# A change to a kernel

A Trainium2 kernel in Tile for eight cores. Each change is traced through the code before it is run; then its result is given, and at the end why.

## The inputs

From the reference program:

~~~python
kernel_name = 'mk_adaln_d1_jaxref_r4_916952'
~~~

The reference program's inputs, by name, type and shape, before any split over the cores:

~~~text
L0_attn_x: bfloat16 [2, 2048, 256]
L0_attn_ln1_w: bfloat16 [256]
L0_attn_ln1_b: bfloat16 [256]
L0_attn_q_w: bfloat16 [64, 256]
L0_attn_q_b: bfloat16 [64]
L0_attn_k_w: bfloat16 [64, 256]
L0_attn_k_b: bfloat16 [64]
L0_attn_v_w: bfloat16 [256, 256]
L0_attn_v_b: bfloat16 [256]
L0_attn_o_w: bfloat16 [256, 256]
L0_attn_o_b: bfloat16 [256]
L0_attn_ln2_w: bfloat16 [256]
L0_attn_ln2_b: bfloat16 [256]
L0_attn_f1_w: bfloat16 [1024, 256]
L0_attn_f1_b: bfloat16 [1024]
L0_attn_f2_w: bfloat16 [256, 1024]
L0_attn_f2_b: bfloat16 [256]
L0_ffn_gate_w: bfloat16 [8, 256]
L0_ffn_w1: bfloat16 [8, 1024, 256]
L0_ffn_b1: bfloat16 [8, 1024]
L0_ffn_w2: bfloat16 [8, 256, 1024]
L0_ffn_b2: bfloat16 [8, 256]
L0_c: bfloat16 [2, 256]
L0_wmod: bfloat16 [256, 1536]
~~~

## The kernel

This version passes the check below.

~~~python
from contextlib import ExitStack
from concourse import bass, mybir
from concourse.libnrt import PhysicalAddress, get_dma_mask_from_physical, logical_to_physical_core_id
BF = mybir.dt.bfloat16
F16 = mybir.dt.float16
F32 = mybir.dt.float32
I32 = mybir.dt.int32
U32 = mybir.dt.uint32
ALU = mybir.AluOpType
ACT = mybir.ActivationFunctionType
ENG = mybir.EngineType
ALL = ("core_a", "core_b", "hbm")
SHARE = {
    "w1n": ("raw", 4), "f1n": ("raw", 4), "ys": ("raw", 4), "f2n": ("raw", 4), "w2n": ("raw", 4),
    "cT0": ("raw", 4), "cT1": ("raw", 4),
    "ho": ("ho", 1), "pre": ("ho", 1), "h": ("xe", 2), "x": ("xe", 2), "xe": ("xe", 2), "x1": ("x1", 1), "xf": ("x1", 1),
    "fw": ("hs", 2), "hs": ("hs", 2), "w1T": ("pe", 2), "w2T": ("pe", 2), "pe": ("pe", 2),
    "wmod": ("wy", 1), "cmp0": ("wy", 1), "cmp1": ("xb", 1),
    "n0": ("n", 2), "hn": ("n", 2), "hn2": ("n", 2), "n3": ("n", 2),
    "xnT": ("xnT", 1), "x2T": ("xnT", 1), "eqk": ("eqk", 1), "posr": ("eqk", 1),
}
def input_shard_spec():
    return {
        "L0_attn_x": ("core_a", ("core_b", "hbm"), None),
        "L0_c": ("core_a", None),
        "L0_ffn_w1": (ALL, None, None),
        "L0_ffn_w2": (ALL, None, None),
    }
def kernel(tc, ins, outs):
    nc = tc.nc
    V, S, G, T = nc.vector, nc.scalar, nc.gpsimd, nc.tensor
    out = outs[0]
    def a(n):
        return ins["L0_attn_" + n]
    def f(n):
        return ins["L0_ffn_" + n]
    with tc.sbuf_pool(name="sb", bufs=1) as sb, tc.psum_pool(name="ps", bufs=1) as pp, ExitStack() as es:
        def tl(shape, dt, name, bufs=1):
            tag, bufs = SHARE.get(name, (name, bufs))
            return sb.tile(shape, dt, name=name, tag=tag, bufs=bufs)
        def pt(shape, dt, name, tag="ps", bufs=5):
            return pp.tile(shape, dt, name=name, tag=tag, bufs=bufs)
        kvall = tl([64, 8, 260], BF, "kvall")
        w1all = [tl([128, 8, 1024], BF, f"w1all{k}") for k in range(2)]
        w2all = tl([128, 8, 2048], BF, "w2all")
        oall = [tl([128, 8, 256], BF, f"oall{i}") for i in range(4)]
        cc = es.enter_context(
            tc.collective(
                replica_groups=[list(range(8))],
                shared_outs=[t[:] for t in [kvall, *w1all, w2all, *oall]],
                sems=7,
            )
        )
        es.enter_context(tc.manual_schedule(engines={ENG.PE, ENG.DVE, ENG.Activation, ENG.Pool}))
        ones = tl([128, 256], BF, "ones")
        V.memset(ones[:], 1.0)
        idb = tl([128, 128], BF, "idb")
        G.affine_select(out=idb[:], in_=ones[:, 0:128], pattern=[[-1, 128]], compare_op=ALU.is_equal, fill=0.0, base=0, channel_multiplier=1)
        eps = tl([128, 1], F32, "eps")
        V.memset(eps[:], 1e-5)
        one = tl([128, 1], F32, "one")
        V.memset(one[:], 1.0)
        warm = tl([128, 1], F32, "warm")
        S.activation(warm[:], eps[:], ACT.Tanh)
        neg1 = tl([128, 1], F32, "neg1")
        V.memset(neg1[:], -1.0)
        va6 = tl([6, 128], BF, "va6")
        qkb = tl([128, 128], BF, "qkb")
        V.memset(qkb[:], 0.0)
        V.memset(qkb[32:33, :], 1.0)
        vbo = tl([128, 256], BF, "vbo")
        V.memset(vbo[:], 0.0)
        vr = tl([128, 128], BF, "vr")
        V.memset(vr[:], 0.0)
        yls = [tl([128, 2, 1024], BF, f"yl{j}") for j in range(2)]
        V.memset(yls[0][:], 0.0)
        crow = tl([2, 128], BF, "crow")
        x = tl([128, 4, 256], BF, "x")
        xv = a("x")[0].rearrange("(i p) d -> p i d", p=128)
        wmod = tl([128, 2, 1536], BF, "wmod")
        wm = ins["L0_wmod"].rearrange("(k p) f -> p k f", p=128)
        qkn = tl([128, 256], BF, "qkn")
        wvn = tl([128, 2, 256], BF, "wvn")
        won = tl([128, 2, 256], BF, "won")
        w1n = tl([128, 8, 256], BF, "w1n")
        f1n = tl([128, 8, 256], BF, "f1n")
        f2n = tl([128, 2, 1024], BF, "f2n")
        w2n = tl([128, 2, 1024], BF, "w2n")
        ob = tl([128, 2, 256], BF, "ob")
        gwn = tl([8, 256], BF, "gwn")
        L = nc.sync.dma_start
        L(out=x[:, 0:2, :], in_=xv[:, 0:2, :])
        L(out=crow[:], in_=ins["L0_c"][:, :].rearrange("o (k p) -> (o k) p", p=128))
        L(out=x[:, 2:4, :], in_=xv[:, 2:4, :])
        L(out=wmod[:, :, 0:512], in_=wm[:, :, 0:512])
        L(out=w1n[:], in_=f("w1")[0].rearrange("(h p) d -> p h d", p=128))
        L(out=qkn[0:64, :], in_=a("q_w")[:, :])
        L(out=qkn[64:128, :], in_=a("k_w")[:, :])
        L(out=won[:], in_=a("o_w").rearrange("(k p) d -> p k d", p=128))
        L(out=wvn[:], in_=a("v_w").rearrange("(k p) d -> p k d", p=128))
        L(out=wmod[:, :, 512:1536], in_=wm[:, :, 512:1536])
        L(out=f1n[:], in_=a("f1_w").rearrange("(h p) d -> p h d", p=128))
        L(out=w2n[:], in_=f("w2")[0].rearrange("(k p) h -> p k h", p=128))
        L(out=f2n[:], in_=a("f2_w").rearrange("(k p) h -> p k h", p=128))
        def vec(dst, lo, n, src):
            G.dma_start(out=dst[lo : lo + n, :], in_=src.rearrange("(k p) -> k p", p=128))
        vec(va6, 0, 2, a("ln1_w"))
        vec(va6, 2, 2, a("ln1_b"))
        vec(va6, 4, 2, a("v_b"))
        G.dma_start(out=gwn[:], in_=f("gate_w")[:, :])
        G.dma_start(out=qkb[0:1, 0:64], in_=a("q_b").rearrange("(o p) -> o p", o=1))
        G.dma_start(out=qkb[0:1, 64:128], in_=a("k_b").rearrange("(o p) -> o p", o=1))
        G.dma_start(out=ob[:, 0, :], in_=a("o_b").rearrange("(o p) -> o p", o=1).to_broadcast([128, 256]))
        G.dma_start(out=ob[:, 1, :], in_=a("f2_b").rearrange("(o p) -> o p", o=1).to_broadcast([128, 256]))
        vec(vr, 88, 2, a("ln2_w"))
        vec(vr, 90, 2, a("ln2_b"))
        vec(vr, 92, 8, a("f1_b"))
        G.dma_start(out=vr[0:64, :], in_=f("b1").rearrange("e (h p) -> (e h) p", p=128))
        G.dma_start(out=vr[64:80, :], in_=f("b2").rearrange("e (h p) -> (e h) p", p=128))
        va = tl([128, 4, 260], BF, "va")
        G.memset(va[:, :, 256:260], 1.0)
        kv = tl([64, 260], BF, "kv")
        G.memset(kv[:, 256:260], 0.0)
        onesf = tl([128, 128], F32, "onesf")
        G.memset(onesf[:], 1.0)
        negm = tl([128, 128], F32, "negm")
        G.memset(negm[:], -1.0 / 256)
        idf = tl([128, 128], F32, "idf")
        G.affine_select(out=idf[:], in_=onesf[:], pattern=[[-1, 128]], compare_op=ALU.is_equal, fill=0.0, base=0, channel_multiplier=1)
        mask = tl([128, 3, 128], BF, "mask")
        G.memset(mask[:, 1, :], 1.0)
        for j in (0, 2):
            G.affine_select(out=mask[:, j, :], in_=ones[:, 0:128], pattern=[[1, 128]], compare_op=ALU.is_ge, fill=0.0, base=0, channel_multiplier=-1)
        pid = G.partition_id()
        wtab = tl([128, 8, 4], F32, "wtab")
        G.memset(wtab[:], 0.0)
        for p in (1, 2, 3, 5, 6, 7):
            G.memset(wtab[:, p, 0 : p % 4], 1.0)
        wsel = tl([128, 4], F32, "wsel")
        G.tensor_copy(wsel[:], wtab[:, bass.ds(pid, 1), :].rearrange("p o r -> p (o r)"))
        ust = tl([128, 128], BF, "ust")
        def stats(src, tiles, name):
            n = len(tiles)
            st = tl([128, n, 6], F32, name + "st")
            mv = tl([128, n, 2], F32, name + "mv")
            for j, i in enumerate(tiles):
                V.bn_stats(st[:, j, :], src[:, i, :])
            for j in range(n):
                V.bn_aggr(mv[:, j, :], st[:, j, :])
            return mv
        def rstd_sqrt(mv, name):
            n = mv.shape[1]
            sd = tl([128, n], F32, name + "sd")
            S.activation(sd[:], mv[:, :, 1], ACT.Sqrt, bias=eps[:])
            return recip(sd, name), sd
        def recip(sd, name):
            r = tl([128, sd.shape[1]], F32, name + "r")
            V.reciprocal(out=r[:], in_=sd[:])
            return r
        def rstd_newton(E, mv, name):
            n = mv.shape[1]
            v = tl([128, n], F32, name + "v")
            E.tensor_scalar(out=v[:], in0=mv[:, :, 1], scalar1=1e-5, scalar2=None, op0=ALU.add)
            y = tl([128, n], F32, name + "y0")
            E.tensor_scalar(out=y[:].bitcast(I32), in0=v[:].bitcast(I32), scalar1=-0.5, scalar2=float(0x5F3759DF), op0=ALU.mult, op1=ALU.add)
            for it in range(2):
                s = tl([128, n], F32, f"{name}s{it}")
                E.tensor_tensor(out=s[:], in0=y[:], in1=y[:], op=ALU.mult)
                c = tl([128, n], F32, f"{name}c{it}")
                y2 = tl([128, n], F32, f"{name}y{it + 1}")
                if E is V:
                    E.scalar_tensor_tensor(out=c[:], in0=s[:], scalar=-0.5, in1=v[:], op0=ALU.mult, op1=ALU.mult)
                    E.scalar_tensor_tensor(out=y2[:], in0=c[:], scalar=1.5, in1=y[:], op0=ALU.add, op1=ALU.mult)
                else:
                    E.tensor_tensor(out=c[:], in0=s[:], in1=v[:], op=ALU.mult)
                    E.tensor_scalar(out=c[:], in0=c[:], scalar1=-0.5, scalar2=1.5, op0=ALU.mult, op1=ALU.add)
                    E.tensor_tensor(out=y2[:], in0=c[:], in1=y[:], op=ALU.mult)
                y = y2
            return y
        def send(dst, src, s):
            cc.remote_dma_broadcast_einops(dst, src, remote_sem=cc.sems[s], repeat="R p f -> S p R f")
        def gt(shape, dt, name):
            return pt(shape, dt, name, tag="gp", bufs=3)
        def warm_pe(n, dep=None, tag="gp"):
            p = pt([128, 256], F32, "wp", tag=tag, bufs={"gp": 3, "ps": 5}[tag])
            d = ones[:, 0:128] if dep is None else dep
            for _ in range(n):
                T.matmul(p[0 : d.shape[1], :], d, ones[:], start=True, stop=True)
        def evac(E, dst, src):
            (E.copy if E is S else E.tensor_copy)(dst, src)
        def trans1q(E, src, dst, k, q):
            p = gt([128, 512], BF, "tp")
            for t in range(4):
                T.transpose(p[:, t * 128 : t * 128 + 128], src[:, q * 4 + t, k * 128 : k * 128 + 128], idb[:])
            evac(E, dst[:, q * 512 : q * 512 + 512], p[:])
        def trans2q(E, src, dst, q):
            p = gt([128, 2, 256], BF, "tp")
            for t in range(2):
                for k in range(2):
                    c = (q * 2 + t) * 128
                    T.transpose(p[:, t, k * 128 : k * 128 + 128], src[:, k, c : c + 128], idb[:])
            evac(E, dst[:, q * 512 : q * 512 + 512], p[:].rearrange("p t d -> p (t d)"))
        def norm1(E, src, dst, i, mv, j, r, nm=None):
            if E is S:
                S.activation(dst[:, i, :], src[:, i, :], ACT.Identity, bias=nm[:], scale=r[:, j : j + 1])
            else:
                V.tensor_scalar(out=dst[:, i, :], in0=src[:, i, :], scalar1=mv[:, j, 0:1], scalar2=r[:, j : j + 1], op0=ALU.subtract, op1=ALU.mult)
        def negmean(mv, j, r, name):
            nm = tl([128, 1], F32, name)
            V.scalar_tensor_tensor(out=nm[:], in0=mv[:, j, 0:1], scalar=-1.0, in1=r[:, j : j + 1], op0=ALU.mult, op1=ALU.mult)
            return nm
        def bc(t, n=2):
            return t.unsqueeze(1).to_broadcast([128, n, 256])
        A, B = (0, 1), (2, 3)
        hA, hB = slice(0, 2), slice(2, 4)
        cp = pt([128, 2], BF, "cp")
        T.transpose(cp[:], crow[:], idb[0:2, 0:2])
        kv0 = T.partition_id() // 4 * 4
        th = tl([128, 2], F32, "th")
        S.activation(th[:], cp[:], ACT.Tanh, scale=0.5)
        S.activation(warm[:], th[:, 0:1], ACT.Sqrt, scale=0.0)
        mv0A = stats(x, A, "l0A")
        ch = tl([128, 2], F32, "ch")
        V.tensor_scalar(out=ch[:], in0=cp[:], scalar1=0.5, scalar2=None, op0=ALU.mult)
        scc = tl([128, 2], BF, "scc")
        V.scalar_tensor_tensor(out=scc[:], in0=th[:], scalar=1.0, in1=ch[:], op0=ALU.add, op1=ALU.mult)
        warm_pe(3)
        mp = pt([128, 512], F32, "mp")
        for k in range(2):
            T.matmul(mp[:], scc[:, k : k + 1].to_broadcast([128, 128]), wmod[:, k, 0:512], start=(k == 0), stop=(k == 1))
        warm_pe(3)
        mv0B = stats(x, B, "l0B")
        r0A, _ = rstd_sqrt(mv0A, "l0A")
        n0 = tl([128, 4, 256], BF, "n0")
        norm1(V, x, n0, 0, mv0A, 0, r0A)
        norm1(V, x, n0, 1, mv0A, 1, r0A)
        r0B, _ = rstd_sqrt(mv0B, "l0B")
        norm1(V, x, n0, 2, mv0B, 0, r0B)
        sa = tl([128, 256], BF, "sa")
        ca1 = tl([128, 256], BF, "ca1")
        S.activation(ca1[:], mp[:, 256:512], ACT.Identity, bias=one[:])
        S.copy(sa[:], mp[:, 0:256])
        norm1(S, x, n0, 3, mv0B, 1, r0B, negmean(mv0B, 1, r0B, "l0Bnm"))
        h = tl([128, 4, 256], BF, "h")
        def modulate(R):
            V.tensor_tensor(out=n0[:, R, :], in0=n0[:, R, :], in1=bc(ca1[:]), op=ALU.mult)
            V.tensor_tensor(out=h[:, R, :], in0=n0[:, R, :], in1=bc(sa[:]), op=ALU.add)
        modulate(hA)
        mv1A = stats(h, A, "l1A")
        modulate(hB)
        vcp = pt([128, 6], BF, "vcp")
        T.transpose(vcp[:], va6[:], idb[0:6, 0:6])
        v6 = tl([128, 6], F32, "v6")
        V.tensor_copy(v6[:], vcp[:])
        vcb = tl([128, 2], BF, "vcb")
        V.tensor_copy(vcb[:], vcp[:, 4:6])
        w1T = tl([128, 2, 1024], BF, "w1T")
        for q in range(2):
            trans1q(S, w1n, w1T[:, 0, :], 0, q)
        send(w1all[0][:, :, 0:512], w1T[:, 0, 0:512], 1)
        sd1A = tl([128, 2], F32, "l1Asd")
        S.activation(sd1A[:], mv1A[:, :, 1], ACT.Sqrt, bias=eps[:])
        mv1B = stats(h, B, "l1B")
        r1A = recip(sd1A, "l1A")
        wqp = pt([128, 2, 128], BF, "wqp")
        for k in range(2):
            T.transpose(wqp[:, k, :], qkn[:, k * 128 : k * 128 + 128], idb[:])
        wqk = tl([128, 2, 128], BF, "wqk")
        S.copy(wqk[:], wqp[:])
        wop = pt([128, 2, 256], BF, "wop")
        for k in range(2):
            for o in range(2):
                T.transpose(wop[:, k, o * 128 : o * 128 + 128], won[:, o, k * 128 : k * 128 + 128], idb[:])
        woT = tl([128, 2, 256], BF, "woT")
        S.copy(woT[:], wop[:])
        warm_pe(4)
        wvp = pt([128, 2, 256], F32, "wvp")
        for k in range(2):
            for m in range(2):
                T.matmul(wvp[:, k, :], wvn[:, m, k * 128 : k * 128 + 128], woT[:, m, :], start=(m == 0), stop=(m == 1))
        vbp = pt([1, 256], F32, "vbp")
        for m in range(2):
            T.matmul(vbp[:], vcb[:, m : m + 1], woT[:, m, :], start=(m == 0), stop=(m == 1))
        warm_pe(3)
        hn = tl([128, 4, 256], BF, "hn")
        norm1(V, h, hn, 0, mv1A, 0, r1A)
        norm1(V, h, hn, 1, mv1A, 1, r1A)
        r1B, sd1B = rstd_sqrt(mv1B, "l1B")
        norm1(V, h, hn, 2, mv1B, 0, r1B)
        norm1(V, h, hn, 3, mv1B, 1, r1B)
        wov = tl([128, 2, 256], BF, "wov")
        S.copy(wov[:], wvp[:])
        def transposed(src, dst, tiles, w, b, E1):
            n = len(tiles) * 128
            c0 = tiles[0] * 128
            for k in range(2):
                p = pt([128, n], BF, "xtp")
                for j, i in enumerate(tiles):
                    T.transpose(p[:, j * 128 : j * 128 + 128], src[:, i, k * 128 : k * 128 + 128], idb[:])
                if k == 0 and E1 is S:
                    S.activation(dst[:, k, c0 : c0 + n], p[:], ACT.Identity, bias=b[:, k : k + 1], scale=w[:, k : k + 1])
                else:
                    V.tensor_scalar(out=dst[:, k, c0 : c0 + n], in0=p[:], scalar1=w[:, k : k + 1], scalar2=b[:, k : k + 1], op0=ALU.mult, op1=ALU.add)
        xnT = tl([128, 2, 512], BF, "xnT")
        transposed(hn, xnT, A, v6[:, 0:2], v6[:, 2:4], S)
        mcp = pt([128, 8], F32, "mcp")
        for j, c0 in enumerate((512, 640, 1280, 1408, 768, 896, 1024, 1152)):
            for k in range(2):
                T.matmul(mcp[:, j : j + 1], wmod[:, k, c0 : c0 + 128], scc[:, k : k + 1], start=(k == 0), stop=(k == 1))
        gtp = pt([128, 2, 8], BF, "gtp")
        for k in range(2):
            T.transpose(gtp[:, k, :], gwn[:, k * 128 : k * 128 + 128], idb[0:8, 0:8])
        mcs = tl([128, 8], F32, "mcs")
        S.copy(mcs[:], mcp[:])
        gT = tl([128, 2, 8], F32, "gT")
        S.copy(gT[:], gtp[:])
        S.activation(warm[:], mcs[:, 0:1], ACT.Exp, scale=0.0)
        kp = gt([128, 4, 64], F32, "kp")
        T.matmul(kp[:], ones[:, 0:128], qkb[:, 64:128].unsqueeze(1).to_broadcast([128, 4, 64]), start=True, stop=False, skip_group_check=True)
        vps = [gt([128, 2, 256], F32, "vp") for _ in range(2)]
        def vbias(vp):
            T.matmul(vp[:], ones[:, 0:128], vbo[:].unsqueeze(1).to_broadcast([128, 2, 256]), start=False, stop=True, skip_group_check=True)
        def kmm(i):
            for k in range(2):
                T.matmul(kp[:, i, :], xnT[:, k, i * 128 : i * 128 + 128], wqk[:, k, 64:128], start=False, stop=(k == 1), skip_group_check=True)
        def vmm(i):
            for k in range(2):
                T.matmul(vps[i // 2][:, i % 2, :], xnT[:, k, i * 128 : i * 128 + 128], wov[:, k, :], start=(k == 0 and i % 2 == 0), stop=False, skip_group_check=True)
        transposed(hn, xnT, B, v6[:, 0:2], v6[:, 2:4], V)
        V.tensor_copy(vbo[0:1, :], vbp[:])
        for i in (0, 1):
            kmm(i)
        for i in (0, 1):
            vmm(i)
        for i in (2, 3):
            kmm(i)
        vbias(vps[0])
        for i in (2, 3):
            vmm(i)
        vbias(vps[1])
        mc = tl([128, 8], F32, "mc")
        lo = tl([128, 4], F32, "lo")
        hi = tl([128, 4], F32, "hi")
        sg = tl([128, 4], F32, "sg")
        G.tensor_scalar(out=lo[:], in0=mcs[:, 0:4], scalar1=-0.25, scalar2=None, op0=ALU.min)
        G.tensor_scalar(out=hi[:], in0=mcs[:, 0:4], scalar1=0.25, scalar2=None, op0=ALU.max)
        G.tensor_scalar(out=sg[:], in0=mcs[:, 0:4], scalar1=0.0, scalar2=None, op0=ALU.is_ge)
        G.tensor_tensor(out=hi[:], in0=hi[:], in1=lo[:], op=ALU.subtract)
        G.tensor_tensor(out=hi[:], in0=hi[:], in1=sg[:], op=ALU.mult)
        G.tensor_tensor(out=mc[:, 0:4], in0=hi[:], in1=lo[:], op=ALU.add)
        G.tensor_copy(mc[:, 4:6], mcs[:, 4:6])
        G.tensor_scalar(out=mc[:, 6:8], in0=mcs[:, 6:8], scalar1=1.0, scalar2=None, op0=ALU.add)
        ga, gb, sb_, cb1 = mc[:, 0:2], mc[:, 2:4], mc[:, 4:6], mc[:, 6:8]
        gS = tl([128, 2, 8], F32, "gS")
        for k in range(2):
            G.tensor_scalar(out=gS[:, k, :], in0=gT[:, k, :], scalar1=cb1[:, k : k + 1], scalar2=None, op0=ALU.mult)
        ho = tl([128, 4, 256], F32, "ho")
        for i in range(4):
            G.tensor_tensor(out=ho[:, i, :], in0=h[:, i, :], in1=ob[:, 0, :], op=ALU.add)
        id2 = tl([64, 2, 64], BF, "id2")
        for j in range(2):
            G.tensor_copy(id2[:, j, :], idb[0:64, 0:64])
        wid = tl([64, 3, 128], BF, "wid")
        for r in range(3):
            G.tensor_scalar(out=wid[:, r, :], in0=id2[:].rearrange("p a b -> p (a b)"), scalar1=wsel[0:64, r : r + 1], scalar2=None, op0=ALU.mult)
        ek = tl([128, 4, 64], F32, "ek")
        k2 = tl([128, 4, 2, 64], BF, "k2")
        S.activation(ek[:], kp[:], ACT.Exp, bias=neg1[:])
        V.tensor_copy(va[:, 1, 0:256], vps[0][:, 1, :])
        V.scalar_tensor_tensor(out=k2[:, :, 0, :], in0=ek[:], scalar=1.0, in1=kp[:], op0=ALU.min, op1=ALU.max)
        S.copy(va[:, 0, 0:256], vps[0][:, 0, :])
        S.copy(va[:, 2, 0:256], vps[1][:, 0, :])
        V.tensor_copy(va[:, 3, 0:256], vps[1][:, 1, :])
        S.copy(k2[:, :, 1, :], k2[:, :, 0, :])
        qp = pt([128, 256], F32, "qp")
        def qmm(hf):
            R = slice(hf * 64, hf * 64 + 64)
            T.matmul(qp[R, :], qkb[:, 0:64], ones[:], start=True, stop=False)
            for k in range(2):
                T.matmul(qp[R, :], wqk[:, k, 0:64], xnT[:, k, hf * 256 : hf * 256 + 256], start=False, stop=(k == 1))
        qmm(0)
        kvp = pt([64, 257], F32, "kvp")
        for i in range(4):
            T.matmul(kvp[:], k2[:, i, 0, :], va[:, i, 0:257], start=(i == 0), stop=(i == 3))
        V.tensor_copy(kv[:, 0:257], kvp[:])
        send(kvall[:], kv[:], 0)
        send(w1all[0][:, :, 512:1024], w1T[:, 0, 512:1024], 1)
        qmm(1)
        kTp = pt([128, 4, 128], BF, "kTp")
        for i in range(4):
            T.transpose(kTp[:, i, :], k2[:, i, :, :].rearrange("p a b -> p (a b)"), idb[:])
        h0p = pt([128, 257], F32, "h0p")
        for i in range(2):
            T.matmul(h0p[:], k2[:, i, :, :].rearrange("p a b -> p (a b)"), va[:, i, 0:257], start=(i == 0), stop=(i == 1))
        eq = tl([128, 256], F32, "eqk")
        S.activation(eq[:], qp[:], ACT.Exp, bias=neg1[:])
        kT = tl([128, 256], BF, "kT")
        for hf in range(2):
            R = slice(hf * 64, hf * 64 + 64)
            V.tensor_copy(kT[R, :].rearrange("p (j t) -> p j t", j=2), kTp[R, hf * 2 : hf * 2 + 2, :])
        qT = tl([128, 256], BF, "qT")
        V.scalar_tensor_tensor(out=qT[:], in0=eq[:], scalar=1.0, in1=qp[:], op0=ALU.min, op1=ALU.max)
        h0 = tl([128, 257], BF, "h0")
        S.copy(h0[:], h0p[:])
        S.activation(warm[:], eq[:, 0:1], ACT.Sqrt, scale=0.0)
        sT = []
        for hf in range(2):
            R = slice(hf * 64, hf * 64 + 64)
            sp = gt([128, 384], F32, "sp")
            T.matmul(sp[:, 0:256], kT[R, 0:128], qT[R, 0:256], start=True, stop=True)
            T.matmul(sp[:, 256:384], kT[R, 128:256], qT[R, 128:256], start=True, stop=True)
            s_ = tl([128, 384], BF, f"sT{hf}")
            V.tensor_tensor(out=s_[:], in0=sp[:], in1=mask[:].rearrange("p a b -> p (a b)"), op=ALU.mult)
            sT.append(s_)
        gap = gt([128, 256], F32, "gap")
        for k in range(2):
            T.matmul(gap[:, k * 128 : k * 128 + 128], mc[:, k : k + 1].to_broadcast([128, 128]), idf[:], start=True, stop=True)
        gar = tl([128, 256], F32, "gar")
        S.copy(gar[:], gap[:])
        gad = tl([128, 2, 128], BF, "gad")
        for k in range(2):
            S.activation(gad[:, k, :], idb[:], ACT.Identity, scale=mc[:, k : k + 1])
        xb = tl([128, 4, 256], F32, "xb")
        xbr = tl([128, 256], F32, "xbr")
        G.tensor_tensor(out=xbr[:], in0=gar[:], in1=ob[:, 1, :], op=ALU.mult)
        for i in range(4):
            G.tensor_tensor(out=xb[:, i, :], in0=x[:, i, :], in1=xbr[:], op=ALU.add)
        fw = tl([128, 4160], BF, "fw")
        f1T = fw[:, 0:2048].rearrange("p (k h) -> p k h", k=2)
        f2T = fw[:, 2048:4160].rearrange("p (t d) -> p t d", t=8)
        def gate2(E, q):
            p = gt([128, 2, 256], F32, "tp")
            for t in range(2):
                for k in range(2):
                    c = (q * 2 + t) * 128
                    T.matmul(p[:, t, k * 128 : k * 128 + 128], f2n[:, k, c : c + 128], gad[:, k, :], start=True, stop=True)
            evac(E, f2T[:, q * 2 : q * 2 + 2, 0:256], p[:])
        nps = []
        def local(i):
            hf, j = i // 2, i % 2
            R = slice(hf * 64, hf * 64 + 64)
            np_ = pt([128, 257], F32, "nump")
            T.matmul(np_[:], sT[hf][:, j * 128 : j * 128 + 128], va[:, hf * 2, 0:257], start=True, stop=False)
            if j:
                T.matmul(np_[:], sT[hf][:, 256:384], va[:, i, 0:257], start=False, stop=False)
            if hf:
                T.matmul(np_[:], qT[R, j * 128 : j * 128 + 128], h0[R, :], start=False, stop=False)
            nps.append(np_)
        trans1q(V, f1n, f1T[:, 0, :], 0, 0)
        trans1q(S, w1n, w1T[:, 1, :], 1, 0)
        local(0), local(1), local(2), local(3)
        trans1q(V, f1n, f1T[:, 1, :], 1, 0)
        w2T = tl([128, 2048], BF, "w2T")
        cc.wait_inc(cc.sems[0], 16, acquire=[kvall[:]])
        pfp = pt([128, 257], F32, "pfp")
        for r in range(3):
            T.matmul(pfp[:], wid[:, r, :], kvall[:, bass.ds(kv0 + r, 1), 0:257].rearrange("p o f -> p (o f)"), start=(r == 0), stop=(r == 2))
        pf = tl([128, 257], BF, "pf")
        V.tensor_copy(pf[:], pfp[:])
        trans1q(S, w1n, w1T[:, 1, :], 1, 1)
        send(w1all[1][:], w1T[:, 1, :], 1)
        cc.wait_inc(cc.sems[1], 48, acquire=[w1all[0][:], w1all[1][:]])
        for i in range(4):
            hf, j = i // 2, i % 2
            R = slice(hf * 64, hf * 64 + 64)
            T.matmul(nps[i][:], qT[R, j * 128 : j * 128 + 128], pf[R, :], start=False, stop=True)
        x1 = tl([128, 4, 256], F32, "x1")
        den = tl([128, 4], F32, "den")
        def den1(i):
            V.tensor_scalar(out=den[:, i : i + 1], in0=nps[i][:, 256:257], scalar1=1e-6, scalar2=None, op0=ALU.add)
        def rec1(i):
            V.reciprocal(out=den[:, i : i + 1], in_=den[:, i : i + 1])
        def x11(i):
            V.scalar_tensor_tensor(out=x1[:, i, :], in0=nps[i][:, 0:256], scalar=den[:, i : i + 1], in1=ho[:, i, :], op0=ALU.mult, op1=ALU.add)
        hn2 = tl([128, 4, 256], BF, "hn2")
        x2T = tl([128, 2, 512], BF, "x2T")
        den1(0), den1(1), rec1(0), rec1(1), x11(0), x11(1)
        gsp = gt([128, 2, 8], F32, "gsp")
        for k in range(2):
            T.matmul(gsp[:, 0, :], negm[:], gS[:, k, :], start=(k == 0), stop=(k == 1))
        for k in range(2):
            T.matmul(gsp[:, 1, :], sb_[:, k : k + 1].to_broadcast([128, 128]), gT[:, k, :], start=(k == 0), stop=(k == 1))
        gsc = tl([128, 2, 8], F32, "gsc")
        V.tensor_copy(gsc[:], gsp[:])
        gC = tl([128, 2, 8], F32, "gC")
        gaC = tl([128, 2, 8], BF, "gaC")
        for k in range(2):
            G.tensor_tensor(out=gC[:, k, :], in0=gsc[:, 0, :], in1=gS[:, k, :], op=ALU.add)
        for k in range(2):
            G.tensor_scalar(out=gaC[:, k, :], in0=gC[:, k, :], scalar1=mc[:, k : k + 1], scalar2=None, op0=ALU.mult)
        trans1q(S, f1n, f1T[:, 0, :], 0, 1)
        trans1q(S, f1n, f1T[:, 1, :], 1, 1)
        vrp = gt([128, 128], BF, "vrp")
        T.transpose(vrp[:], vr[:], idb[:])
        vc = tl([128, 128], F32, "vc")
        S.copy(vc[:], vrp[:])
        gate2(S, 0)
        warm_pe(4, tag="ps")
        fgp = gt([128, 8, 8], F32, "fgp")
        for t in range(8):
            for k in range(2):
                T.matmul(fgp[:, t, :], f2n[:, k, t * 128 : t * 128 + 128], gaC[:, k, :], start=(k == 0), stop=(k == 1))
        mv2A = stats(x1, A, "l2A")
        den1(2), den1(3), rec1(2), rec1(3)
        sd2A = tl([128, 2], F32, "l2Asd")
        S.activation(sd2A[:], mv2A[:, :, 1], ACT.Sqrt, bias=eps[:])
        S.activation(warm[:], sd2A[:, 0:1], ACT.Gelu, scale=0.0)
        x11(2)
        r2A = recip(sd2A, "l2A")
        norm1(V, x1, hn2, 0, mv2A, 0, r2A)
        norm1(V, x1, hn2, 1, mv2A, 1, r2A)
        S.copy(f2T[:, :, 256:264], fgp[:])
        warm_pe(4, tag="ps")
        transposed(hn2, x2T, A, vc[:, 88:90], vc[:, 90:92], S)
        x11(3)
        mv2B = stats(x1, B, "l2B")
        r2B = rstd_newton(V, mv2B, "l2B")
        norm1(V, x1, hn2, 2, mv2B, 0, r2B)
        norm1(V, x1, hn2, 3, mv2B, 1, r2B)
        pre = tl([128, 4, 256], F32, "pre")
        for i in range(4):
            G.tensor_tensor(out=pre[:, i, :], in0=x1[:, i, :], in1=gar[:], op=ALU.mult)
            G.tensor_tensor(out=pre[:, i, :], in0=pre[:, i, :], in1=xb[:, i, :], op=ALU.add)
        G.affine_select(out=ust[:], in_=ones[:, 0:128], pattern=[[1, 128]], compare_op=ALU.is_gt, fill=0.0, base=0, channel_multiplier=-1)
        iota8 = tl([128, 8], F32, "iota8")
        G.iota(iota8[:], pattern=[[1, 8]], base=0, channel_multiplier=0, allow_small_or_imprecise_dtypes=True)
        slotid = tl([128, 4], F32, "slotid")
        G.iota(slotid[:], pattern=[[128, 4]], base=0, channel_multiplier=1, allow_small_or_imprecise_dtypes=True)
        iota1 = tl([128, 512], F16, "iota1")
        G.iota(iota1[:], pattern=[[1, 512]], base=1, channel_multiplier=0, allow_small_or_imprecise_dtypes=True)
        x2 = tl([128, 4, 256], F32, "x2")
        n3 = tl([128, 4, 256], BF, "n3")
        xf = tl([128, 2, 2, 2, 128], F32, "xf")
        lg = tl([128, 4, 8], F32, "lg")
        mx = tl([128, 4, 8], F32, "mx")
        mi = tl([128, 4, 8], U32, "mi")
        mif = tl([128, 4, 2], F32, "mif")
        m12 = tl([128, 4, 2, 8], BF, "m12")
        yp, gls = {}, {}
        def f1mm(hf, t):
            gp = gt([128, 256], F32, "gp")
            for k in range(2):
                T.matmul(gp[:], f1T[:, k, t * 128 : t * 128 + 128], x2T[:, k, hf * 256 : hf * 256 + 256], start=(k == 0), stop=(k == 1))
            gls[t] = gl = tl([128, 256], BF, "gl", bufs=4)
            S.activation(gl[:], gp[:], ACT.Gelu, bias=vc[:, 92 + t : 93 + t])
        def f2mm(hf, t):
            for j in range(2):
                if t == 0:
                    yp[hf, j] = pt([128, 264], F32, "yp")
                T.matmul(yp[hf, j][:], gls[t][:, j * 128 : j * 128 + 128], f2T[:, t, :], start=(t == 0), stop=(t == 7), skip_group_check=True)
        def addx2(hf):
            for j in range(2):
                V.tensor_tensor(out=x2[:, hf * 2 + j, :], in0=yp[hf, j][:, 0:256], in1=pre[:, hf * 2 + j, :], op=ALU.add)
        def xftrans(hf, E):
            p = pt([128, 2, 2, 128], F32, "xfp")
            for j in range(2):
                for k in range(2):
                    T.transpose(p[:, j, k, :], pre[:, hf * 2 + j, k * 128 : k * 128 + 128], idf[:])
            for j in range(2):
                evac(E, xf[:, hf, j, :, :], p[:, j, :, :])
        def logits(hf):
            for j in range(2):
                for k in range(2):
                    T.matmul(yp[hf, j][:, 256:264], xf[:, hf, j, k, :], gC[:, k, :], start=False, stop=False, skip_group_check=True)
        def top2(hf, r3):
            tiles = (A, B)[hf]
            for j, i in enumerate(tiles):
                V.scalar_tensor_tensor(out=lg[:, i, :], in0=yp[hf, j][:, 256:264], scalar=r3[:, j : j + 1], in1=gsc[:, 1, :], op0=ALU.mult, op1=ALU.add)
            for i in tiles:
                V.max(mx[:, i, :], lg[:, i, :])
            for i in tiles:
                V.max_index(mi[:, i, :], mx[:, i, :], lg[:, i, :])
            R = (hA, hB)[hf]
            V.tensor_copy(mif[:, R, :], mi[:, R, 0:2])
            V.tensor_tensor(
                out=m12[:, R, :, :],
                in0=iota8[:].unsqueeze(1).unsqueeze(1).to_broadcast([128, 2, 2, 8]),
                in1=mif[:, R, :].unsqueeze(3).to_broadcast([128, 2, 2, 8]),
                op=ALU.is_equal,
            )
        f1mm(0, 0)
        f1mm(0, 1)
        V.memset(yls[1][:], 0.0)
        gb2 = tl([128, 8, 2], F32, "gb2")
        G.tensor_tensor(out=gb2[:], in0=vc[:, 64:80].rearrange("p (e k) -> p e k", k=2), in1=gb.unsqueeze(1).to_broadcast([128, 8, 2]), op=ALU.mult)
        for t in range(2, 10):
            if t < 8:
                f1mm(0, t)
            if t in (2, 3, 5):
                gate2(S, {2: 1, 3: 2, 5: 3}[t])
            if t in (4, 6, 7, 8):
                trans2q(V, w2n, w2T, {4: 0, 6: 1, 7: 2, 8: 3}[t])
            f2mm(0, t - 2)
            if t == 8:
                xftrans(0, V)
        send(w2all[:], w2T[:], 2)
        cc.wait_inc(cc.sems[2], 16, acquire=[w2all[:]])
        transposed(hn2, x2T, B, vc[:, 88:90], vc[:, 90:92], V)
        logits(0)
        addx2(0)
        mv3A = stats(x2, A, "l3A")
        r3A = rstd_newton(V, mv3A, "l3A")
        for t in range(10):
            if t < 8:
                f1mm(1, t)
            if t >= 2:
                f2mm(1, t - 2)
            if t == 3:
                xftrans(1, V)
            if t == 6:
                logits(1)
        top2(0, r3A)
        norm1(V, x2, n3, 0, mv3A, 0, r3A)
        norm1(V, x2, n3, 1, mv3A, 1, r3A)
        S.activation(warm[:], gls[7][:, 0:1], ACT.Sqrt, scale=0.0)
        warm_pe(8)
        addx2(1)
        mv3B = stats(x2, B, "l3B")
        r3B, _ = rstd_sqrt(mv3B, "l3B")
        warm_pe(8, n3[:, 0, 0:128])
        top2(1, r3B)
        for j in range(2):
            norm1(S, x2, n3, 2 + j, mv3B, j, r3B, negmean(mv3B, j, r3B, f"l3Bnm{j}"))
        dl = tl([128, 4], F32, "dl")
        g12 = tl([128, 2, 4], F32, "g12")
        warm_pe(8)
        zero8 = tl([128, 8], F32, "zero8")
        V.memset(zero8[:], 0.0)
        bs = tl([128, 2, 9], F32, "bs")
        V.memset(bs[:], 0.0)
        rkp = pt([128, 5, 2, 8], F32, "rkp")
        mflat = m12[:].rearrange("p i c e -> p i (c e)")
        rflat = rkp[:].rearrange("p i c e -> p i (c e)")
        T.matmul(rflat[:, 0:4, :], ust[:], mflat, start=True, stop=False, skip_group_check=True)
        for i in range(4):
            T.matmul(rflat[:, i + 1 : 5, :], ones[:, 0:128], mflat[:, i : i + 1, :].to_broadcast([128, 4 - i, 16]), start=False, stop=False, skip_group_check=True)
            T.matmul(rkp[:, :, 1, :], ones[:, 0:128], m12[:, i, 0:1, :].to_broadcast([128, 5, 8]), start=False, stop=(i == 3), skip_group_check=True)
        slots = tl([128, 8], I32, "slots")
        V.tensor_scalar(out=slots[:], in0=rkp[:, 4, 1, :], scalar1=1.0, scalar2=None, op0=ALU.max)
        rk2 = tl([128, 4, 2, 8], F32, "rk2")
        V.scalar_tensor_tensor(out=rk2[:], in0=rkp[:, 0:4, :, :], scalar=1.0, in1=m12[:], op0=ALU.add, op1=ALU.mult)
        G.tensor_tensor(out=dl[:], in0=mx[:, :, 1], in1=mx[:, :, 0], op=ALU.subtract)
        S.activation(dl[:], dl[:], ACT.Tanh, scale=0.5)
        G.tensor_scalar(out=g12[:, 0, :], in0=dl[:], scalar1=-0.5, scalar2=0.5, op0=ALU.mult, op1=ALU.add)
        G.tensor_scalar(out=g12[:, 1, :], in0=dl[:], scalar1=0.5, scalar2=0.5, op0=ALU.mult, op1=ALU.add)
        rk = tl([128, 4, 8], F32, "rk")
        V.tensor_tensor(out=rk[:], in0=rk2[:, :, 0, :], in1=rk2[:, :, 1, :], op=ALU.add)
        warm_pe(12)
        WHY = "sums of 0/1 masks over this core's 512 tokens, each token choosing two different experts"
        shp = {}
        regv = {}
        for eng, nm, et in ((T, "t", ENG.PE), (V, "v", ENG.DVE), (S, "s", ENG.Activation)):
            _, cv = nc.values_load_multi_w_load_instructions(slots[0:1, :], engines=[et], min_val=1, max_val=512, skip_runtime_bounds_check_because=WHY)
            regs = [eng.shape_register(e) for e in range(8)]
            for q in range(2):
                eng.move_shape(regs[q * 4 : q * 4 + 4], [[(1, cv[q * 4 + j])] for j in range(4)])
            shp[nm] = regs
        cmp_ = [tl([128, 2, 1024], BF, f"cmp{c}") for c in range(2)]
        cT = [tl([128, 4, 512], BF, f"cT{c}") for c in range(2)]
        posr = tl([128, 2, 512], F16, "posr")
        pos = tl([128, 4, 2], F16, "pos")
        pes, xes, hss, pys = {}, {}, {}, {}
        def sr(ap, nm, e):
            return ap.shape_from_register(shp[nm][e])
        def onehot(e):
            pes[e] = pe = tl([128, 4, 512], BF, "pe")
            for i in range(4):
                V.tensor_scalar(out=sr(pe[:, i, :], "v", e), in0=sr(iota1[:], "v", e), scalar1=rk[:, i, e : e + 1], scalar2=None, op0=ALU.is_equal)
        def gather(e):
            xes[e] = xe = tl([128, 2, 512], BF, "xe", bufs=2)
            for d in range(2):
                px = pt([128, 512], F32, "px")
                for i in range(4):
                    T.matmul(sr(px[:], "t", e), n3[:, i, d * 128 : d * 128 + 128], sr(pes[e][:, i, :], "t", e), start=(i == 0), stop=(i == 3))
                if d == 0:
                    V.tensor_scalar(out=sr(xe[:, d, :], "v", e), in0=sr(px[:], "v", e), scalar1=cb1[:, d : d + 1], scalar2=sb_[:, d : d + 1], op0=ALU.mult, op1=ALU.add)
                else:
                    S.activation(sr(xe[:, d, :], "s", e), sr(px[:], "s", e), ACT.Identity, bias=sb_[:, d : d + 1], scale=cb1[:, d : d + 1])
        def hidden(e, t):
            if t == 0:
                hss[e] = tl([128, 8, 512], BF, "hs")
            hs = hss[e]
            ph = pt([128, 512], F32, "ph")
            for k in range(2):
                T.matmul(sr(ph[:], "t", e), w1all[k][:, e, t * 128 : t * 128 + 128], sr(xes[e][:, k, :], "t", e), start=(k == 0), stop=(k == 1))
            b = vc[:, e * 8 + t : e * 8 + t + 1]
            if t % 2 == 0:
                V.tensor_scalar(out=sr(hs[:, t, :], "v", e), in0=sr(ph[:], "v", e), scalar1=b, scalar2=0.0, op0=ALU.add, op1=ALU.max)
            else:
                S.activation(sr(hs[:, t, :], "s", e), sr(ph[:], "s", e), ACT.Relu, bias=b)
        def output(e, j):
            d = j // 4
            if j % 4 == 0:
                pys[e, d] = pt([128, 512], F32, "py", tag="gp", bufs=3)
            py = pys[e, d]
            for t in (j % 4 * 2, j % 4 * 2 + 1):
                T.matmul(sr(py[:], "t", e), w2all[:, e, t * 256 + d * 128 : t * 256 + d * 128 + 128], sr(hss[e][:, t, :], "t", e), start=(t == 0), stop=(t == 7))
            if j % 4 == 3:
                S.activation(sr(yls[e % 2][:, d, 0:512], "s", e), sr(py[:], "s", e), ACT.Identity, bias=gb2[:, e, d : d + 1], scale=gb[:, d : d + 1])
        def compact(e, E1):
            yl = yls[e % 2]
            V.tensor_copy(cmp_[0][:, :, bass.ds(base[V][8 + e], 512)], yl[:, :, 0:512])
            E1.tensor_copy(cmp_[1][:, :, bass.ds(base[E1][16 + e], 512)], yl[:, :, bass.ds(base[E1][e], 512)])
        def combiner(j):
            G.tensor_scalar(out=cT[j % 2][:, j // 2, :], in0=posr[:, j % 2, :], scalar1=slotid[:, j // 2 : j // 2 + 1], scalar2=None, op0=ALU.is_equal)
        onehot(0)
        onehot(1)
        gather(0)
        rks = tl([128, 5, 2, 8], F32, "rks")
        V.tensor_copy(rks[:], rkp[:])
        for c in range(2):
            V.tensor_tensor_scan(out=bs[:, c, 1:9], data0=rks[:, 4, c, :], data1=zero8[:], initial=0.0, op0=ALU.add, op1=ALU.add)
        vals = tl([128, 3, 8], I32, "vals")
        off = tl([128, 2, 8], F32, "off")
        pm = tl([128, 4, 2, 8], F32, "pm")
        vf = tl([128, 3, 8], F32, "vf")
        G.tensor_copy(vf[:, 0, :], rks[:, 4, 0, :])
        G.tensor_copy(vf[:, 1, :], bs[:, 0, 0:8])
        G.tensor_tensor(out=vf[:, 2, :], in0=bs[:, 1, 0:8], in1=bs[:, 0, 0:8], op=ALU.subtract)
        G.tensor_copy(vals[:], vf[:])
        G.tensor_copy(off[:, 0, :], bs[:, 0, 0:8])
        G.tensor_tensor(out=off[:, 1, :], in0=bs[:, 1, 0:8], in1=bs[:, 0, 1:9], op=ALU.subtract)
        G.tensor_tensor(out=pm[:], in0=rks[:, 0:4, :, :], in1=off[:].unsqueeze(1).to_broadcast([128, 4, 2, 8]), op=ALU.add)
        G.tensor_tensor(out=pm[:], in0=pm[:], in1=m12[:], op=ALU.mult)
        base = {}
        def bases(E, eng):
            _, base[E] = nc.values_load_multi_w_load_instructions(vals[0:1, :, :].rearrange("p a e -> p (a e)"), engines=[eng], min_val=0, max_val=512, skip_runtime_bounds_check_because=WHY)
        bases(G, ENG.Pool)
        for e in range(-1, 8):
            for t in range(8):
                if e + 1 < 8:
                    hidden(e + 1, t)
                if e >= 0:
                    output(e, t)
                if t == 3:
                    if e + 2 < 8:
                        gather(e + 2)
                    if e >= 1:
                        compact(e - 1, G if e < 7 else V)
            if e + 3 < 8:
                onehot(e + 3)
            if e == -1:
                pos32 = tl([128, 4, 2], F32, "pos32")
                V.tensor_reduce(out=pos32[:], in_=pm[:], axis=mybir.AxisListType.X, op=ALU.add)
                V.tensor_copy(pos[:], pos32[:])
                bases(V, ENG.DVE)
                for c in range(2):
                    pp_ = pt([128, 512], F32, "posp")
                    for i in range(4):
                        T.matmul(pp_[:, i * 128 : i * 128 + 128], pos[:, i, c : c + 1].to_broadcast([128, 128]), idb[:], start=True, stop=True)
                    S.copy(posr[:, c, :], pp_[:])
            if e < 7:
                combiner(e + 1)
        warm_pe(8, tag="ps")
        compact(7, V)
        ys = tl([128, 2, 4, 256], BF, "ys")
        for c in range(2):
            for s in range(4):
                tp = pt([128, 256], BF, "tp")
                for d in range(2):
                    T.transpose(tp[:, d * 128 : d * 128 + 128], cmp_[c][:, d, s * 128 : s * 128 + 128], idb[:])
                (S.copy if s % 2 else V.tensor_copy)(ys[:, c, s, :], tp[:])
        o2s = {}
        for i in range(4):
            ab = [pt([128, 256], F32, "ab") for c in range(2)]
            for c in range(2):
                for s in range(4):
                    T.matmul(ab[c][:], cT[c][:, s, i * 128 : i * 128 + 128], ys[:, c, s, :], start=(s == 0), stop=(s == 3))
            o1 = tl([128, 256], F32, "o1", bufs=2)
            V.scalar_tensor_tensor(out=o1[:], in0=ab[0][:], scalar=g12[:, 0, i : i + 1], in1=x2[:, i, :], op0=ALU.mult, op1=ALU.add)
            o2s[i] = o2 = tl([128, 256], BF, f"o2{i}")
            V.scalar_tensor_tensor(out=o2[:], in0=ab[1][:], scalar=g12[:, 1, i : i + 1], in1=o1[:], op0=ALU.mult, op1=ALU.add)
        ov = out.rearrange("b n d -> (b n) d").rearrange("(r i p) d -> p i r d", r=8, p=128)
        for arm in tc.SwitchCoreId([ENG.Pool, ENG.SP, ENG.Activation]):
            rank = arm.logical % 8
            phys = logical_to_physical_core_id(arm.logical - rank, arm.node_id_4, trn_type="TRN2")
            pa = PhysicalAddress.from_phys(phys)
            for i in range(4):
                cc.remote_dma(
                    oall[i][:, rank, :],
                    o2s[i][:],
                    remote_sem=cc.sems[3 + i],
                    pid=pa.pnc,
                    routing_id=pa.rid,
                    dma_engine_mask=get_dma_mask_from_physical(arm.pa.phys, phys),
                )
            if rank == 0:
                for i in range(4):
                    cc.wait_inc(cc.sems[3 + i], 96, acquire=[oall[i][:]])
                    (nc.sync if i % 2 == 0 else nc.scalar).dma_start(out=ov[:, i, :, :], in_=oall[i][:])
~~~

## The check

Each version is built for the chip and then run in the instruction-level simulator with its race detector on. The run must end, and the outputs must be finite and agree with the reference within bounds. A version can fail by a data race, a semaphore race, a deadlock, NaN or inf, wrong values, a read of memory that it has not written, or a refusal by the build. The simulator fills memory that was never written with NaN and refuses most reads of bytes that still belong to an earlier tile. Tile gives a tile its slot at its first write; tiles of one tag take their slots in the order in which the code first writes them, while other ready work may be reordered; a deadlock over slots is found when the kernel is built.

## Change 1, to the kernel above

~~~diff
--- before.py
+++ after.py
@@ -338,6 +338,7 @@
         for i in (2, 3):
             vmm(i)
         vbias(vps[1])
+        warm_pe(1, tag="ps")
         mc = tl([128, 8], F32, "mc")
         lo = tl([128, 4], F32, "lo")
         hi = tl([128, 4], F32, "hi")
@@ -389,6 +390,7 @@
         kTp = pt([128, 4, 128], BF, "kTp")
         for i in range(4):
             T.transpose(kTp[:, i, :], k2[:, i, :, :].rearrange("p a b -> p (a b)"), idb[:])
+        warm_pe(2, tag="ps")
         h0p = pt([128, 257], F32, "h0p")
         for i in range(2):
             T.matmul(h0p[:], k2[:, i, :, :].rearrange("p a b -> p (a b)"), va[:, i, 0:257], start=(i == 0), stop=(i == 1))
@@ -500,6 +502,10 @@
         for t in range(8):
             for k in range(2):
                 T.matmul(fgp[:, t, :], f2n[:, k, t * 128 : t * 128 + 128], gaC[:, k, :], start=(k == 0), stop=(k == 1))
+        pre = tl([128, 4, 256], F32, "pre")
+        def prefix(i):
+            G.tensor_tensor(out=pre[:, i, :], in0=x1[:, i, :], in1=gar[:], op=ALU.mult)
+            G.tensor_tensor(out=pre[:, i, :], in0=pre[:, i, :], in1=xb[:, i, :], op=ALU.add)
         mv2A = stats(x1, A, "l2A")
         den1(2), den1(3), rec1(2), rec1(3)
         sd2A = tl([128, 2], F32, "l2Asd")
@@ -517,10 +523,7 @@
         r2B = rstd_newton(V, mv2B, "l2B")
         norm1(V, x1, hn2, 2, mv2B, 0, r2B)
         norm1(V, x1, hn2, 3, mv2B, 1, r2B)
-        pre = tl([128, 4, 256], F32, "pre")
-        for i in range(4):
-            G.tensor_tensor(out=pre[:, i, :], in0=x1[:, i, :], in1=gar[:], op=ALU.mult)
-            G.tensor_tensor(out=pre[:, i, :], in0=pre[:, i, :], in1=xb[:, i, :], op=ALU.add)
+        prefix(2), prefix(3)
         G.affine_select(out=ust[:], in_=ones[:, 0:128], pattern=[[1, 128]], compare_op=ALU.is_gt, fill=0.0, base=0, channel_multiplier=-1)
         iota8 = tl([128, 8], F32, "iota8")
         G.iota(iota8[:], pattern=[[1, 8]], base=0, channel_multiplier=0, allow_small_or_imprecise_dtypes=True)
@@ -578,36 +581,32 @@
                 in1=mif[:, R, :].unsqueeze(3).to_broadcast([128, 2, 2, 8]),
                 op=ALU.is_equal,
             )
-        f1mm(0, 0)
-        f1mm(0, 1)
-        V.memset(yls[1][:], 0.0)
+        G.memset(yls[1][:], 0.0)
         gb2 = tl([128, 8, 2], F32, "gb2")
         G.tensor_tensor(out=gb2[:], in0=vc[:, 64:80].rearrange("p (e k) -> p e k", k=2), in1=gb.unsqueeze(1).to_broadcast([128, 8, 2]), op=ALU.mult)
-        for t in range(2, 10):
-            if t < 8:
-                f1mm(0, t)
-            if t in (2, 3, 5):
-                gate2(S, {2: 1, 3: 2, 5: 3}[t])
-            if t in (4, 6, 7, 8):
-                trans2q(V, w2n, w2T, {4: 0, 6: 1, 7: 2, 8: 3}[t])
-            f2mm(0, t - 2)
-            if t == 8:
+        for s in range(18):
+            if s < 16:
+                f1mm(s // 8, s % 8)
+            if s in (2, 3, 5):
+                gate2(S, {2: 1, 3: 2, 5: 3}[s])
+            if s >= 2:
+                f2mm((s - 2) // 8, (s - 2) % 8)
+            if s == 6:
+                transposed(hn2, x2T, B, vc[:, 88:90], vc[:, 90:92], V)
+            if 7 <= s <= 10:
+                trans2q(V, w2n, w2T, s - 7)
+            if s == 10:
+                send(w2all[:], w2T[:], 2)
+                cc.wait_inc(cc.sems[2], 16, acquire=[w2all[:]])
+                addx2(0)
                 xftrans(0, V)
-        send(w2all[:], w2T[:], 2)
-        cc.wait_inc(cc.sems[2], 16, acquire=[w2all[:]])
-        transposed(hn2, x2T, B, vc[:, 88:90], vc[:, 90:92], V)
-        logits(0)
-        addx2(0)
-        mv3A = stats(x2, A, "l3A")
-        r3A = rstd_newton(V, mv3A, "l3A")
-        for t in range(10):
-            if t < 8:
-                f1mm(1, t)
-            if t >= 2:
-                f2mm(1, t - 2)
-            if t == 3:
+                mv3A = stats(x2, A, "l3A")
+                r3A = rstd_newton(V, mv3A, "l3A")
+            if s == 12:
+                logits(0)
+            if s == 13:
                 xftrans(1, V)
-            if t == 6:
+            if s == 15:
                 logits(1)
         top2(0, r3A)
         norm1(V, x2, n3, 0, mv3A, 0, r3A)
~~~

### Trace

1. Hunks in order.
 (a) `warm_pe(1, tag="ps")` after `vbias(vps[1])`: one `wp` tile, tag `ps` (5 banks).
 (b) `warm_pe(2, tag="ps")` after the `kTp` transposes: one more `wp` tile in tag `ps`.
 (c) `pre = tl(...)` moves up and `def prefix(i)` is defined: tag `ho`, 1 slot, Pool reads of `x1`, `gar`, `xb`.
 (d) The loop over four tiles of `pre` is replaced by `prefix(2), prefix(3)`.
 (e) `V.memset(yls[1][:], 0.0)` becomes a Pool memset. The two t loops become one `s` loop of 18 trips; `transposed(... B ...)`, `trans2q`, `send`, `wait_inc`, `addx2(0)`, `xftrans`, `logits` and the l3A statistics change place.

2. Hunk (a): can the extra `wp` tile starve tag `ps`? The `wp` tile is written by a matmul of `ones[:, 0:128]` and `ones[:]` and has no reader, so its slot frees when that matmul ends. Earlier `ps` tiles still possibly live there are `vbp` (read by `V.tensor_copy(vbo[0:1, :], vbp[:])`, which stands before `vbias`), `mcp` and `gtp` (both copied by ScalarE already), and the `xtp` pairs (evacuated inside `transposed`). None of those readers needs a later PE instruction. It closes.

3. Hunk (b): live `ps` tiles are `qp` (read by `eq` and `qT` later), `kvp` (copied to `kv`), `kTp` (copied to `kT` later), then `wp`, then `h0p`. That is at most five, and `wp` frees by itself. The vector copies of `kTp` come after PE work on `h0p` in code, but depend only on `kTp`. No cycle shows.

4. Hunks (c) and (d): who writes `pre`? In the old code, `for i in range(4):` wrote `pre[:, 0, :]` through `pre[:, 3, :]`. The new `prefix(i)` body writes only `pre[:, i, :]`. The calls shown are `prefix(2), prefix(3)`. Are there calls of `prefix(0)` and `prefix(1)` elsewhere? The diff would show an added call as a plus line. The plus lines between hunk (c) and hunk (d) are only the `pre` line, the `def` and its two bodies. The line numbers agree: the offset is +2 before hunk (c), four lines are added, and the next hunk begins at old 517, new 523, an offset of +6, so no hidden line exists between them. Between hunk (d) at old 517 and hunk (e) at old 578 the offset is +6 less three net removed lines, which is +3, and 578 maps to 581; again no hidden line. In hunk (e) no `prefix` call appears, and after it no further hunk is present. So `prefix(0)` and `prefix(1)` are never called.

5. Is `pre[:, 0, :]` or `pre[:, 1, :]` read? `addx2(0)` has `in1=pre[:, hf * 2 + j, :]` with hf = 0, j = 0 and 1, giving rows 0 and 1. `xftrans(0, V)` transposes `pre[:, hf * 2 + j, k * 128 : k * 128 + 128]`, again rows 0 and 1. Both are called at `s == 10`. Did anything else write these bytes under the name `pre`? `addx2` writes `x2`, not `pre`. `ho` shares the tag (`"ho": ("ho", 1), "pre": ("ho", 1)`) and the single slot, so its bytes sit in the same place: `ho[:, 0, :]` and `ho[:, 1, :]` occupy exactly those 2048 bytes per partition. The slot passes to `pre` at `prefix(2)`, after the last reader of `ho`, `x11(3)`. The read at `s == 10` is then of bytes that still belong to an earlier tile, which the simulator refuses. This is certain on every schedule.

6. Could something earlier fail, in the build or the simulator? Slot of `pre`: its first write is `prefix(2)` on Pool; it needs `x1` row 2, `gar`, `xb` and the release of `ho` after `x11(3)` on the Vector engine, which stands earlier in the code and needs no Pool work after `prefix(2)`. No cycle.

7. The `s` loop, `gl` tiles: `gl` has 4 slots. At s = 0, f1mm(0,0); at s = 2, f1mm(0,2) then f2mm(0,0); at s = 8, f1mm(1,0) overwrites `gls[0]`, while f2mm(0,6) reads `gls[6]`; at s = 9, f2mm(0,7) reads `gls[7]`; at s = 10, f2mm(1,0) reads the new `gls[0]`; at s = 17, f2mm(1,7). At most three tiles are live, so 4 slots suffice.

8. Order of `f2T`: gate2 at s = 2, 3, 5 writes pairs 2-3, 4-5, 6-7; readers f2mm(0,2) at s = 4, f2mm(0,4) at s = 6, f2mm(0,6) at s = 8 come later. `x2T` columns 256:512 are written at s = 6 and first read by f1mm(1,0) at s = 8.

9. PSUM tag `ps` in the loop: yp[0,0] and yp[0,1] from s = 2, two `xtp` at s = 6 (freed by their Vector evacuation), yp[1,0] and yp[1,1] at s = 10, then `xfp` as the fifth. Slots come from a free pool, so five is enough. Tag `gp`: `gp`, `tp` tiles are each evacuated promptly by ScalarE or VectorE.

10. `logits(0)` at s = 12 and f2mm: yp[0,j] columns 256:264 were begun by f2mm(0,0) with `start=True` over all 264 columns, so their written bits are set and the logits accumulate. PSUM holds each yp tile in its own bank, so the `first_mm` of yp[1,j] clears no bits of yp[0,j], the zero region being one bank as the Trainium skill states in its PSUM page. `logits(1)` at s = 15 precedes f2mm(1,6), with skip flags, and adds onto set bits.

11. `send(w2all[:], w2T[:], 2)` at s = 10 follows the last `trans2q` (s = 10, q = 3), and `cc.wait_inc(cc.sems[2], 16, ...)` still follows it; the count is unchanged. `G.memset(yls[1][:], 0.0)` targets SBUF, legal for Pool, and the first use of `yls[1]` is far later.

12. Weighing: the other moved work closes. The rows 0 and 1 of `pre` have no writer and are read by `addx2(0)` and `xftrans(0, V)` at `s == 10`. The forecast is that the run is refused there for a read of bytes left by `ho`; wrong values or NaN would follow only if that read were let through.

Verdict before the run: it reads memory that it has not written, or goes out of bounds (chance of passing: 2 in 100).

### Result

The version read memory that it had not written, or went out of bounds.

~~~text
concourse.bass_interp.WorkerFailure: Worker process crashed during simulation: 1 (exit code 1), 2 (exit code 1), 3 (exit code 1), 4 (exit code 1), 5 (exit code 1), 6 (exit code 1), 7 (exit code 1), 8 (exit code 1)
Worker 1 raised RuntimeError: Attempt to read data for sbuf tensor pre_617 (id: 112) accessed memory that's potentially conflicting with
- ho_417 (line 40, id: 86)
(The other workers' errors are in this exception's `raised`, and on stderr.)
~~~

## Trying a fix

Steps 4 and 5 found it: `pre_617` is refused over `ho_417` because rows 0 and 1 have no `prefix` call. With `pre` in the single-slot tag of `ho`, a repair must write both rows after `x11(3)` has freed the single `ho` slot; the line `prefix(2), prefix(3)` already stands there.

~~~diff
--- before.py
+++ after.py
@@ -524,5 +524,5 @@
         norm1(V, x1, hn2, 2, mv2B, 0, r2B)
         norm1(V, x1, hn2, 3, mv2B, 1, r2B)
-        prefix(2), prefix(3)
+        prefix(0), prefix(1), prefix(2), prefix(3)
         G.affine_select(out=ust[:], in_=ones[:, 0:128], pattern=[[1, 128]], compare_op=ALU.is_gt, fill=0.0, base=0, channel_multiplier=-1)
         iota8 = tl([128, 8], F32, "iota8")
~~~

All four rows of `pre` now have a writer before `addx2(0)` and `xftrans(0, V)` read them, and the first write follows `x11(3)`, so the slot of `ho` passes on without a cycle. Two more rows of Pool work stand before `gb2` and need only earlier results. The remaining risk is a slot cycle in the merged `s` loop, hidden until now: tag `ps` reaches exactly five banks at `s == 10`, which fits. Chance of passing: 92 in 100.

The patched version passed the check.

The run confirms that giving rows 0 and 1 their writers is enough, and that the merged `s` loop builds and runs with them; the patched version was not run on a chip. The patch cures the fault. It gives up nothing in the order of Pool's work: rows 0 and 1 still come before rows 2 and 3. The two calls could also stand directly after `x11(3)`, which would leave that order as it is, since no other Pool instruction stands between. The slot cycle that the try called hidden until now was not hidden in change 1: a deadlock over slots is found when the kernel is built, and that build had finished before the read was refused. No run tested the other hunks alone.

## Why change 1 failed

The rule comes from the check: most reads of bytes that still belong to an earlier tile are refused. A slot that passes to a new tile does not bring its rows with it; each row that is read needs its own write first. In the passing kernel the four-trip loop supplied them before `addx2(0)` and `xftrans(0, V)`.

By the code, a chip would be harmed too (not run): the old `ho` values would enter `x2` and the router's logits of the first two token tiles.

The trace in hindsight. The forecast was right. Step 4 decided it: it searched every hunk for the two missing calls and used the hunk offsets to show that no line was hidden. Step 5 then joined the readers to the shared slot, and both steps hold.

The first result settled the doubt over the build, which finished. It left open what later instructions would have done after the refused read; the patched version passed, so no second fault stood behind it. The trace named none.

To carry over. When a loop that fills a tile is turned into a helper called per index, list the calls and match them against every row that readers index, above all where the tile's slot held another tile before.
